# A change to a kernel

A Trainium2 kernel in raw Bass. Each change is traced through the code before it is run; then its result is given, and at the end why.

## The inputs

The reference program's inputs, by name, type and shape:

~~~text
r_ds_input: float32 [2048, 13]
r_sp_input: int32 [2048, 26]
L0_rec_emb_tables: float32 [26, 12500, 32]
L0_rec_lin_tables: float32 [26, 12500, 1]
L0_rec_lin_w: float32 [1, 13]
L0_rec_lin_b: float32 [1]
L0_rec_w1: float32 [256, 45]
L0_rec_b1: float32 [256]
L0_rec_w2: float32 [128, 256]
L0_rec_b2: float32 [128]
L0_rec_fw: float32 [1, 128]
L0_rec_fb: float32 [1]
~~~

## The kernel

This version passes the check below. Parts that the changes do not touch are left out, as marked.

~~~python
import itertools
import concourse.bass as bass
from concourse import mybir
from contextlib import ExitStack
def build_deep_fm(nc, dense_rows, dense_cols, first, sparse, cols, table, tabs, w1x, w2t, b2c, fwc, linw, out):
    fp32 = mybir.dt.float32
    bf16 = mybir.dt.bfloat16
    fp16 = mybir.dt.float16
    f32r = mybir.dt.float32r
    i32 = mybir.dt.int32
    ALU = mybir.AluOpType
    ACT = mybir.ActivationFunctionType
    AX = mybir.AxisListType
    P = 128
    X, B = w1x.shape[0], dense_rows.shape[1]
    TILES = B // P
    F = sparse.shape[1] // TILES
    CATS = table.shape[0] // F
    W = table.shape[1]
    E = W - 1
    H1 = w1x.shape[1]
    H2 = w2t.shape[1]
    HC = H1 // P
    MMF = tabs.shape[0]
    J, CHUNKS = 14, 7
    CS = J * W
    TW = CHUNKS * CS
    assert tabs.shape[2] == TW
    TB = 4
    N = TB * P
    BLOCKS = TILES // TB
    SUMMED = MMF - 1
    A0, B0 = 2 * TB, TILES - 2
    PEF = [MMF if A0 <= t < A0 + TB or t >= B0 else SUMMED for t in range(TILES)]
    GF = [F - PEF[t] for t in range(TILES)]
    GMAX = max(GF)
    SQ, SUM, BOTH = slice(0, E), slice(E, 2 * E), slice(E, E + W)
    LIN = slice(2 * E, 2 * E + 1)
    X_PAIRS, X_LIN, X_DENSE = slice(0, E), slice(E, W), slice(W, X)
    X_SQ, X_END, X_LAST_LIN = slice(2 * E, 3 * E), slice(0, 3 * E), slice(3 * E, 3 * E + 1)
    X_GAP = slice(E, 2 * E)
    V = E + W
    D = linw.shape[1]
    RING = 4
    SLOTS = 3 * CHUNKS
    R = MMF * TILES
    FIRST_ACT = 2
    SINGLE = 5
    def casts_until(f, k):
        return CHUNKS * f + (k + 1 if f < MMF - 1 else min(k, SINGLE) + 1)
    MUL, SHIFT = 293, 12
    assert all(h * MUL >> SHIFT == h // J for h in range(J * CHUNKS))
    JOBS = [(f, b * TB) for f in range(SUMMED) for b in range(BLOCKS)] + [(SUMMED, A0), (SUMMED, B0)]
    NJ = len(JOBS)
    SIZE = [TB] * (NJ - 1) + [2]
    PAIR = [sum(SIZE[:j]) // 2 for j in range(NJ)]
    PAIRS = sum(SIZE) // 2
    CANDS = 3
    DVE_GATES = [3, 2, 2, 2, 2] + [3] * (NJ - 9) + [2] * 4
    ACT_GATES = [CHUNKS - n for n in DVE_GATES]
    DVE_UNTIL = [sum(DVE_GATES[:j]) for j in range(NJ + 1)]
    ACT_UNTIL = [sum(ACT_GATES[:j]) for j in range(NJ + 1)]
    FIRST_OF = [min(j for j, (g, t) in enumerate(JOBS) if g == f) for f in range(MMF)]
    SUMMED_OF = [JOBS.index((SUMMED - 1, b * TB)) for b in range(BLOCKS)]
    APART = [t for t in range(TILES) if PEF[t] > SUMMED]
    CHUNK_AT = {(FIRST_OF[f - 1] + c // 2, c % 2): (f, c) for f in range(1, MMF - 1) for c in range(CHUNKS)}
    LAST_AT = {(FIRST_OF[MMF - 2] + c // 4, c % 4): c for c in range(SINGLE)}
    LAST_CAST = FIRST_OF[MMF - 2] + 2
    TILE_AT = {2 * t + 2: t for t in range(TILES - 5)}
    TILE_AT[NJ - 7] = TILES - 5
    TILE_IN = {NJ - 4: TILES - 4, NJ - 3: TILES - 3}
    LAST = TILES - 1
    SPLIT = GF[LAST] - 5
    END_PARTS = [range(SPLIT, GF[LAST] - 2), range(GF[LAST] - 2, GF[LAST] - 1), range(GF[LAST] - 1, GF[LAST])]
    def gathered_until(t):
        return 16 * sum(GF[u] for u in range(t % RING, t + 1, RING))
    def codes_until(j):
        return 16 * (j // 3 + (j % 3 == 2))
    TURN, L1A, L1B, L2, L3 = range(5)
    AT = {(0, 6): TURN, (1, 6): L1A, (2, 2): L1B, (3, 0): L2, (3, 5): L3}
    GROUPS = [range(0, TB), range(TB, 2 * TB), range(B0 - 2, B0), range(A0, A0 + TB), range(B0, B0 + 1), range(B0 + 1, TILES)]
    PAIR_G, A_G, E_G, F_G = range(2, 6)
    HIDDEN = {SUMMED_OF[0] + 2: 0, SUMMED_OF[1] + 2: 1}
    AT_A = {(2, 3): TURN, (2, 6): L1A, (3, 1): L1B, (3, 4): L2}
    HALVES = (0, 4)
    AHEAD = 400
    LET_OF = [[30, 30, 30, 440, 40, 40, 40, 340]] + [[135, 101] * TB] * (NJ - 5) + [[175] * 8, [175] * 8, [150] * 8, [280] * 4]
    LET = [0] + list(itertools.accumulate(itertools.chain.from_iterable(LET_OF)))
    assert len(LET) == 1 + sum(SIZE) * len(HALVES)
    assert AHEAD + LET[-1] > 100 * sum(GF)
    def begun_until(n):
        return min(h for h in range(len(LET)) if AHEAD + LET[h] > 100 * n)
    COLS = [slice(g[0] % TB * P, g[-1] % TB * P + P) for g in GROUPS]
    SAMPLES = [slice(g[0] * P, g[-1] * P + P) for g in GROUPS]
    codes_dram = nc.dram_tensor("codes_dram", (R, P), fp16).ap()
    ctx = ExitStack()
    with ctx:
        def sb(name, shape, dt=fp32):
            return ctx.enter_context(nc.sbuf_tensor(name, shape, dt))
        def pb(name, shape, dt=fp32):
            return ctx.enter_context(nc.psum_tensor(name, shape, dt))
        def sem(name):
            return ctx.enter_context(nc.semaphore(name))
# ... lines 104 to 134 left out
        sub_of = sb("sub_of", [P, TILES * MMF])
        sub_i = sb("sub_i", [P, J], i32)
        sub_id = sb("sub_id", [P, J])
        mask = sb("mask", [P, TILES, MMF, J], fp16)
        masked = [sb(f"masked{k}", [P, 2, CS]) for k in range(2)]
        picks = sb("picks", [P, TILES, MMF, W])
        pick_sq = sb("pick_sq", [P, TILES, MMF, E])
        pick_sums = sb("pick_sums", [P, TILES, V])
        last_picks = sb("last_picks", [P, len(APART), V])
        ident = sb("ident", [P, P])
        ident16 = sb("ident16", [P, P], fp16)
        x_and_y = sb("x_and_y", [3 * E + 1, B])
        xT = x_and_y[0:X, :]
        y = x_and_y[2 * E:2 * E + 1, 0:2 * N].rearrange("p (k n) -> p k n", k=2)
        w1_sb = sb("w1_sb", [3 * E, H1])
        w2_sb = sb("w2_sb", [P, HC, H2])
        b2_sb = sb("b2_sb", [H2, 1])
        fw_sb = sb("fw_sb", [H2, 1])
        linw_sb = sb("linw_sb", [P, D])
        dense_sb = sb("dense_sb", [P, TILES, D])
        dense_lin = sb("dense_lin", [P, TILES])
        h1 = sb("h1", [P, HC, N])
        h2 = sb("h2", [P, N])
        sum_sq = sb("sum_sq", [2 * E, N])
        cand = [pb(f"cand{k}", [P, 2, N]) for k in range(CANDS)]
        bank_a = pb("bank_a", [P, N])
        bank_b = pb("bank_b", [P, N])
        end = [cand[(PAIRS + k) % CANDS] for k in range(2)]
        TOTAL = [bank_b, bank_b, bank_b, bank_a, bank_b, bank_b]
# ... lines 164 to 166 left out
        YP = [bank_b, bank_b, bank_b, end[1][:, 1, :], bank_a, bank_a]
# ... lines 168 to 175 left out
        codes_in = [sem(f"codes_in{k}") for k in range(3)]
        made_ids = sem("made_ids")
        made_idle = sem("made_idle")
        made_ident = sem("made_ident")
        consts_made = sem("consts_made")
        idx_step = sem("idx_step")
        idx_set = sem("idx_set")
        col_step = sem("col_step")
        sub_step = sem("sub_step")
        mask_made = sem("mask_made")
        gaps_cleared = sem("gaps_cleared")
        w1_scaled = sem("w1_scaled")
        high_made = sem("high_made")
        high_shown = sem("high_shown")
        low_made = sem("low_made")
        key_spread = sem("key_spread")
        key_copied = sem("key_copied")
        distance_made = sem("distance_made")
        dve_gates = sem("dve_gates")
# ... lines 195 to 211 left out
        folded = sem("folded")
# ... lines 213 to 221 left out
        y_made = sem("y_made")
        stored = [sem(f"stored{k}") for k in range(2)]
        block = ctx.enter_context(nc.Block(no_gpsimd_drain=True))
        @block.sync
        def _(sp):
            sp.dma_start(first_raw[:, :], first).then_inc(first_idx_in, 16)
            for c in range(CHUNKS):
                sp.dma_start(stage[:, c * CS:(c + 1) * CS], tabs[0, :, c * CS:(c + 1) * CS]).then_inc(first_in[c], 16)
                if c == 1:
                    sp.dma_start(col_raw[:, :], cols).then_inc(cols_in, 16)
            sp.dma_start(idx_raw[:, :], sparse).then_inc(idx_in, 16)
            sp.wait_ge(gaps_cleared, 2)
            sp.dma_start(xT[X_DENSE, :], dense_rows).then_inc(weights_in, 16)
            sp.dma_start(w1_sb[0:X, :], w1x).then_inc(weights_in, 16)
            sp.dma_start(w2_sb[:, :, :], w2t.rearrange("(c p) n -> p c n", p=P)).then_inc(weights_in, 16)
            sp.dma_start(b2_sb[:, :], b2c).then_inc(weights_in, 16)
            sp.dma_start(fw_sb[:, :], fwc).then_inc(weights_in, 16)
            sp.dma_start(linw_sb[:, :], linw).then_inc(weights_in, 16)
            sp.dma_start(dense_sb[:, :, :].rearrange("p t d -> p (t d)"), dense_cols).then_inc(weights_in, 16)
            sp.wait_ge(col_step, 8)
            sp.dma_start(codes_dram, col_code[:, :]).then_inc(codes_out, 16)
            sp.wait_ge(codes_out, 16)
            def load_codes(j):
                f, t = JOBS[j]
                src = codes_dram[f * TILES + t:f * TILES + t + SIZE[j], :].rearrange("t p -> (t p)")
                sp.dma_start(codes[j % 3][:, 0:SIZE[j] * P],
                             src.unsqueeze(0).broadcast_to([P, SIZE[j] * P])).then_inc(codes_in[j % 3], 16)
            for j in range(2, 4):
                load_codes(j)
            for f in range(1, MMF):
                sp.wait_ge(low_made, casts_until(f - 1, CHUNKS - 1))
                sp.dma_start(stage[:, :], tabs[f, :, :]).then_inc(stage_in, 16)
                for j in range(FIRST_OF[f - 1] + 4, min(FIRST_OF[f] + 4, NJ)):
                    sp.wait_ge(distance_made, ACT_UNTIL[j - 2])
                    if j > 4:
                        sp.wait_ge(key_copied, j - 4)
                    load_codes(j)
            for m in range(len(GROUPS)):
                sp.wait_ge(y_made, m + 1)
                sp.dma_start(out[SAMPLES[m], :].rearrange("n o -> o n"), y[:, m % 2, COLS[m]]).then_inc(stored[m % 2], 16)
            sp.wait_ge(stored[0], 16 * 3)
            sp.wait_ge(stored[1], 16 * 3)
        @block.gpsimd
        def _(pool):
            pool.iota(field_base[:, :], pattern=[[CATS, F]], base=0, channel_multiplier=0).then_inc(made_ids, 1)
            pool.iota(key_i[:, 0, :], pattern=[[P, CHUNKS]], base=0, channel_multiplier=1).then_inc(made_ids, 1)
            pool.iota(key_i[:, 1, :], pattern=[[-P, CHUNKS]], base=0, channel_multiplier=-1).then_inc(made_ids, 1)
            pool.iota(sub_i[:, :], pattern=[[1, J]], base=0, channel_multiplier=0).then_inc(made_ids, 1)
            pool.memset(ident[:, :], 0.0).then_inc(made_ident, 1)
# ... lines 271 to 293 left out
        def _(dve):
            def first_rows():
# ... lines 296 to 300 left out
                nc.vector.scalar_tensor_tensor(row_idx[:, 0:F], first_wrap[:, 0:F], 0, field_base[:, :], ALU.max,
                                               ALU.add).then_inc(idx_set, 1)
                nc.vector.tensor_scalar(key_cat[:, :], first_wrap[:, F:], 0, None, ALU.max).then_inc(key_step, 1)
                dve.wait_ge(key_step, 3)
                nc.vector.tensor_scalar(key_hi[:, :], key_cat[:, :], 7, None, ALU.arith_shift_right).then_inc(key_step, 1)
                nc.vector.tensor_scalar(key_lo[:, :], key_cat[:, :], P - 1, None, ALU.bitwise_and).then_inc(key_step, 1)
                dve.wait_ge(key_step, 5)
# ... lines 308 to 313 left out
            def other_rows():
                nc.vector.tensor_scalar(idx_wrap[:, :], idx_raw[:, :], 0, CATS, ALU.is_lt, ALU.mult).then_inc(idx_step, 1)
                dve.wait_ge(idx_step, 1)
                nc.vector.scalar_tensor_tensor(idx_wrap[:, :], idx_raw[:, :], CATS - 1, idx_wrap[:, :], ALU.min,
                                               ALU.add).then_inc(idx_step, 1)
                dve.wait_ge(idx_step, 2)
                nc.vector.scalar_tensor_tensor(
                    row_idx[:, F:].rearrange("p (t f) -> p t f", f=F), idx_wrap[:, F:].rearrange("p (t f) -> p t f", f=F),
                    0, field_base[:, :].unsqueeze(1).broadcast_to([P, TILES - 1, F]), ALU.max, ALU.add).then_inc(idx_set, 1)
            def find_codes(part):
                if part == 0:
# ... lines 325 to 329 left out
                    dve.wait_ge(col_step, 2)
                    nc.vector.tensor_scalar(col_raw[:, :], col_wrap[:, :], 0, None, ALU.max).then_inc(col_step, 1)
                    dve.wait_ge(col_step, 3)
                    nc.vector.tensor_scalar(col_hi[:, :], col_raw[:, :], 7, None, ALU.arith_shift_right).then_inc(col_step, 1)
                else:
                    nc.vector.tensor_scalar(col_wrap[:, :], col_raw[:, :], P - 1, None, ALU.bitwise_and).then_inc(col_step, 1)
                    dve.wait_ge(col_step, 5)
                    nc.vector.tensor_scalar(col_hi[:, :], col_hi[:, :], MUL, None, ALU.mult).then_inc(col_step, 1)
                    dve.wait_ge(col_step, 6)
                    nc.vector.tensor_scalar(col_raw[:, :], col_hi[:, :], SHIFT, None, ALU.arith_shift_right).then_inc(col_step, 1)
                    dve.wait_ge(col_step, 7)
                    nc.vector.scalar_tensor_tensor(col_code[:, :], col_raw[:, :], P, col_wrap[:, :], ALU.mult,
                                                   ALU.add).then_inc(col_step, 1)
            def find_subs():
                nc.vector.tensor_scalar(sub_hi[:, :].rearrange("p (t f) -> p t f", f=MMF),
                                        idx_wrap[:, :].rearrange("p (t f) -> p t f", f=F)[:, :, 0:MMF], 0, None,
                                        ALU.max).then_inc(sub_step, 1)
                dve.wait_ge(sub_step, 1)
                nc.vector.tensor_scalar(sub_hi[:, :], sub_hi[:, :], 7, None, ALU.arith_shift_right).then_inc(sub_step, 1)
                dve.wait_ge(sub_step, 2)
                nc.vector.tensor_scalar(sub_work[:, :], sub_hi[:, :], MUL, None, ALU.mult).then_inc(sub_step, 1)
                dve.wait_ge(sub_step, 3)
                nc.vector.tensor_scalar(sub_work[:, :], sub_work[:, :], SHIFT, None,
                                        ALU.arith_shift_right).then_inc(sub_step, 1)
                dve.wait_ge(sub_step, 4)
                nc.vector.scalar_tensor_tensor(sub_of[:, :], sub_work[:, :], -J, sub_hi[:, :], ALU.mult,
                                               ALU.add).then_inc(sub_step, 1)
            def make_mask(b):
                t = slice(b * TB, (b + 1) * TB)
                c = slice(b * TB * MMF, (b + 1) * TB * MMF)
                nc.vector.tensor_tensor(mask[:, t, :, :].rearrange("p t f s -> p (t f) s"),
                                        sub_of[:, c].unsqueeze(2).broadcast_to([P, TB * MMF, J]),
                                        sub_id[:, :].unsqueeze(1).broadcast_to([P, TB * MMF, J]),
                                        ALU.is_equal).then_inc(mask_made, 1)
            def make_gates(j, k0, k1):
                if j < 2:
                    dve.wait_ge(key_spread, 2 * j + 1)
                else:
                    dve.wait_ge(key_copied, j - 1)
                for k in range(k0, k1):
                    g = j * CHUNKS + k
                    if g >= SLOTS:
                        dve.wait_ge(gates_used, g - SLOTS + 1)
                    nc.vector.tensor_scalar(gates[:, g % SLOTS, 0:SIZE[j] * P], bank_a[:, 0:SIZE[j] * P], key_of[:, k:k + 1], None,
                                            ALU.is_equal).then_inc(dve_gates, 1)
            def low_piece(f, c0, c1):
                dve.wait_ge(high_made, casts_until(f, c1 - 1))
                nc.vector.tensor_tensor(low[f % 2][:, c0:c1, :].rearrange("p c m -> p (c m)"),
                                        stage[:, c0 * CS:c1 * CS],
                                        high[f % 2][:, c0:c1, :].rearrange("p c m -> p (c m)"),
                                        ALU.subtract).then_inc(low_made, 1)
            def low_chunk(f, c):
                dve.wait_ge(high_shown, (f - 1) * CHUNKS + c + 1)
                nc.vector.tensor_tensor(low[f % 2][:, c, :], stage[:, c * CS:(c + 1) * CS], bank_b[:, 0:CS],
                                        ALU.subtract).then_inc(low_made, 1)
            def pick(j, h):
                f, t = JOBS[j][0], JOBS[j][1] + 2 * h
                p = PAIR[j] + h
                if h == 0:
                    dve.wait_ge(half_matched, j + 1)
                else:
                    dve.wait_ge(gates_used, (j + 1) * CHUNKS)
                if p >= 2:
                    dve.wait_ge(pick_summed, p - 1)
                dve.wait_ge(mask_made, t // TB + 1)
                nc.vector.tensor_tensor(masked[p % 2][:, :, :].rearrange("p t (s w) -> p t s w", w=W),
                                        cand[p % CANDS][:, :, 0:CS].rearrange("p t (s w) -> p t s w", w=W),
                                        mask[:, t:t + 2, f, :].unsqueeze(3).broadcast_to([P, 2, J, W]),
                                        ALU.mult).then_inc(picked, 1)
                dve.wait_ge(picked, p + 1)
                to = picks[:, t:t + 2, f, :]
                if f == SUMMED:
                    to = last_picks[:, APART.index(t):APART.index(t) + 2, BOTH]
                nc.vector.tensor_reduce(to, masked[p % 2][:, :, :].rearrange("p t (s w) -> p t w s", w=W),
                                        AX.X, ALU.add).then_inc(pick_summed, 1)
            def pick_last(i):
                p, t = PAIRS - 1, B0 + i
                if i == 0:
                    dve.wait_ge(first_matched, 1)
                else:
                    dve.wait_ge(gates_used, NJ * CHUNKS)
                dve.wait_ge(pick_summed, p - 1)
                nc.vector.tensor_tensor(masked[p % 2][:, i, :].rearrange("p (s w) -> p s w", w=W),
                                        cand[p % CANDS][:, i, 0:CS].rearrange("p (s w) -> p s w", w=W),
                                        mask[:, t, SUMMED, :].unsqueeze(2).broadcast_to([P, J, W]),
                                        ALU.mult).then_inc(picked, 1)
                dve.wait_ge(picked, p + 1 + i)
                nc.vector.tensor_reduce(last_picks[:, TB + i, BOTH], masked[p % 2][:, i, :].rearrange("p (s w) -> p w s", w=W),
                                        AX.X, ALU.add).then_inc(pick_summed, 1)
            def sum_dense():
                dve.wait_ge(weights_in, 16 * 7)
                nc.vector.tensor_tensor(dense_sb[:, :, :], dense_sb[:, :, :],
                                        linw_sb[:, :].unsqueeze(1).broadcast_to([P, TILES, D]),
                                        ALU.mult).then_inc(dense_summed, 1)
                dve.wait_ge(dense_summed, 1)
                nc.vector.tensor_reduce(dense_lin[:, :], dense_sb[:, :, :], AX.X, ALU.add).then_inc(dense_summed, 1)
            def sum_picks(b, i0, i1, parts):
                c = slice(b * TB + i0, b * TB + i1)
                dve.wait_ge(pick_summed, 2 * (SUMMED_OF[b] + 1))
                dve.wait_ge(reduced, 2 * min(b * TB + TB, B0))
                nc.vector.tensor_reduce(pick_sums[:, c, BOTH], picks[:, c, 0:parts, :].rearrange("p t f w -> p t w f"),
                                        AX.X, ALU.add).then_inc(picks_reduced, 1)
            def add_dense(b, n):
                c = slice(b * TB, (b + 1) * TB)
                dve.wait_ge(dense_summed, 2)
                dve.wait_ge(picks_reduced, n)
                nc.vector.tensor_tensor(pick_sums[:, c, V - 1], pick_sums[:, c, V - 1], dense_lin[:, c],
                                        ALU.add).then_inc(lin_added, 1)
            def sum_pick_squares(b, i0, i1, parts, n):
                c = slice(b * TB + i0, b * TB + i1)
                dve.wait_ge(picks_squared, n)
                nc.vector.tensor_reduce(pick_sums[:, c, SQ], pick_sq[:, c, 0:parts, :].rearrange("p t f e -> p t e f"),
                                        AX.X, ALU.add).then_inc(picks_reduced, 1)
            def sum_rows(t, n, f0, f1, to, to_sq):
                nc.vector.tensor_reduce(to, rows[t % RING][:, f0 * W:f1 * W]
                                        .rearrange("p (f w) -> p w f", w=W), AX.X, ALU.add).then_inc(reduced, 1)
                dve.wait_ge(squared, n + 1)
                nc.vector.tensor_reduce(to_sq, squares[:, f0 * E:f1 * E]
                                        .rearrange("p (f e) -> p e f", e=E), AX.X, ALU.add).then_inc(reduced, 1)
            def sum_tile(t):
                dve.wait_ge(gathered[t % RING], gathered_until(t))
                sum_rows(t, t, 0, GF[t], picks[:, t, SUMMED, :], pick_sq[:, t, SUMMED, :])
            def make_x(m):
                w = COLS[m]
                dve.wait_ge(sums_squared, m + 1)
                nc.vector.tensor_tensor(xT[X_PAIRS, SAMPLES[m]], sum_sq[SUM, w], TOTAL[m][SQ, w], ALU.subtract).then_inc(x_made, 1)
            def copy_sums(m):
                dve.wait_ge(folded, m + 1)
                nc.vector.tensor_copy(x_and_y[X_SQ, SAMPLES[m]], TOTAL[m][SQ, COLS[m]]).then_inc(x_made, 1)
                nc.vector.tensor_copy(x_and_y[X_LAST_LIN, SAMPLES[m]], TOTAL[m][LIN, COLS[m]]).then_inc(lin_copied, 1)
            def relu1(m, c):
                w = COLS[m]
                dve.wait_ge(h1_done, m * HC + c + 1)
                nc.vector.tensor_scalar(h1[:, c, w], (H1A, H1B)[c][m][:, w], 0.0, None, ALU.max).then_inc(h1_made[c], 1)
            def add_lin(m):
                w = COLS[m]
                dve.wait_ge(y_done, m + 1)
                dve.wait_ge(lin_copied, m + 1)
                if m >= 2:
                    dve.wait_ge(stored[m % 2], 16 * (m // 2))
                nc.vector.tensor_tensor(y[:, m % 2, w], YP[m][0:1, w], xT[X_LIN, SAMPLES[m]],
                                        ALU.add).then_inc(y_summed, 1)
            nc.vector.memset(idle[:, :], 0.0).then_inc(made_idle, 1)
            nc.vector.memset(x_and_y[X_GAP, SAMPLES[F_G]], 0.0).then_inc(gaps_cleared, 1)
            nc.vector.memset(w1_sb[X_GAP, :], 0.0).then_inc(gaps_cleared, 1)
            dve.wait_ge(made_ids, 4)
            nc.vector.tensor_copy(key_of[:, :], key_i[:, 0, :]).then_inc(consts_made, 1)
            nc.vector.tensor_copy(minus_key[:, :], key_i[:, 1, :]).then_inc(consts_made, 1)
            nc.vector.memset(one[:, :], 1.0).then_inc(consts_made, 1)
            dve.wait_ge(made_ident, 2)
            nc.vector.tensor_copy(ident16[:, :], ident[:, :]).then_inc(consts_made, 1)
            dve.wait_ge(first_idx_in, 16)
            first_rows()
            dve.wait_ge(consts_made, 4)
            low_piece(0, 0, 1)
            make_gates(0, 0, 2)
# ... lines 486 to 491 left out
            for k in range(4, CHUNKS):
                low_piece(0, k, k + 1)
            make_gates(1, 0, DVE_GATES[1])
            dve.wait_ge(idx_in, 16)
            other_rows()
            nc.vector.tensor_copy(sub_id[:, :], sub_i[:, :]).then_inc(consts_made, 1)
            find_subs()
            dve.wait_ge(consts_made, 5)
            dve.wait_ge(sub_step, 5)
            make_mask(0)
            for j in range(NJ - 2):
                pick(j, 0)
                if (j, 0) in LAST_AT:
                    low_chunk(MMF - 1, LAST_AT[j, 0])
                if j - 1 in SUMMED_OF:
                    b = SUMMED_OF.index(j - 1)
                    sum_pick_squares(b, 0, TB, MMF, b + 1)
                if (j, 0) in CHUNK_AT and CHUNK_AT[j, 0][1] == CHUNKS - 1:
                    low_chunk(*CHUNK_AT[j, 0])
# ... lines 511 to 517 left out
                if j == NJ - 3:
                    sum_tile(TILE_IN[j])
                if j in HIDDEN:
                    add_lin(HIDDEN[j])
                pick(j, 1)
                if (j, 1) in CHUNK_AT:
                    low_chunk(*CHUNK_AT[j, 1])
                if (j, 2) in LAST_AT:
                    low_chunk(MMF - 1, LAST_AT[j, 2])
                if j < BLOCKS - 1:
                    make_mask(j + 1)
                if j + 1 in HIDDEN:
                    make_x(HIDDEN[j + 1])
                if j in SUMMED_OF[:-1]:
                    b = SUMMED_OF.index(j)
                    sum_picks(b, 0, TB, MMF)
                    add_dense(b, 2 * b + 1)
                if (j, 3) in LAST_AT:
                    low_chunk(MMF - 1, LAST_AT[j, 3])
                if j == LAST_CAST:
                    low_piece(MMF - 1, SINGLE, CHUNKS)
                if j in TILE_AT:
                    sum_tile(TILE_AT[j])
                if j == 5:
                    dve.wait_ge(weights_in, 16 * 7)
                    nc.vector.tensor_scalar(w1_sb[X_SQ, :], w1_sb[X_PAIRS, :], -0.5, None, ALU.mult).then_inc(w1_scaled, 1)
                    nc.vector.tensor_scalar(w1_sb[X_PAIRS, :], w1_sb[X_PAIRS, :], 0.5, None, ALU.mult).then_inc(w1_scaled, 1)
                    sum_dense()
            sum_picks(BLOCKS - 1, 0, 2, MMF)
            sum_picks(BLOCKS - 1, 2, TB, SUMMED)
# ... lines 548 to 567 left out
        def _(act):
            def high_piece(f, c0, c1):
                nc.scalar.copy(high[f % 2][:, c0:c1, :].rearrange("p c m -> p (c m)"),
                               stage[:, c0 * CS:c1 * CS]).then_inc(high_made, 1)
            def high_chunk(f, c):
                if c == 0:
                    act.wait_ge(stage_in, 16 * f)
                    if f >= 2:
                        act.wait_ge(gates_used, FIRST_OF[f - 1] * CHUNKS)
                high_piece(f, c, c + 1)
                act.wait_ge(high_made, casts_until(f, c))
                act.wait_ge(low_made, casts_until(f, c) - 1)
                nc.scalar.copy(bank_b[:, 0:CS], high[f % 2][:, c, :]).then_inc(high_shown, 1)
            def copy_keys(j):
                act.wait_ge(codes_in[j % 3], codes_until(j))
                act.wait_ge(dve_gates, DVE_UNTIL[j])
                nc.scalar.copy(bank_a[:, 0:SIZE[j] * P], codes[j % 3][:, 0:SIZE[j] * P]).then_inc(key_copied, 1)
            def measure(j, k):
                c = DVE_GATES[j] + k
                keys = bank_b if j < 2 else codes[j % 3]
                nc.scalar.activation(distance[:, k, 0:SIZE[j] * P], keys[:, 0:SIZE[j] * P], ACT.Square,
                                     bias=minus_key[:, c:c + 1]).then_inc(distance_made, 1)
            def clip(j, k):
                g = j * CHUNKS + DVE_GATES[j] + k
                act.wait_ge(distance_made, ACT_UNTIL[j] + k + 1)
                if g >= SLOTS:
                    act.wait_ge(gates_used, g - SLOTS + 1)
                nc.scalar.activation(gates[:, g % SLOTS, 0:SIZE[j] * P], distance[:, k, 0:SIZE[j] * P], ACT.Relu, bias=one[:, 0:1],
                                     scale=-1.0).then_inc(act_gates, 1)
            def make_gates(j, k0, k1):
                act.wait_ge(act_gates, ACT_UNTIL[j - 1] + min(k1, ACT_GATES[j - 1]))
                for k in range(k0, k1):
                    measure(j, k)
                for k in range(k0, k1):
                    clip(j, k)
            def square_picks(b, i0, i1):
                c = slice(b * TB + i0, b * TB + i1)
                act.wait_ge(pick_summed, 2 * (SUMMED_OF[b] + 1))
                nc.scalar.activation(pick_sq[:, c, 0:SUMMED, :], picks[:, c, 0:SUMMED, 0:E],
                                     ACT.Square).then_inc(picks_squared, 1)
            def square_last(i0, i1):
                act.wait_ge(pick_summed, PAIRS - 3 + i1 // 2 if i1 <= TB else PAIRS - 1 + i1 - TB)
                nc.scalar.activation(last_picks[:, i0:i1, SQ], last_picks[:, i0:i1, SUM],
                                     ACT.Square).then_inc(last_squared, 1)
            def square_rows(t, at, f0, f1):
                if at >= 1:
                    act.wait_ge(reduced, 2 * at)
                nc.scalar.activation(
                    squares[:, f0 * E:f1 * E].rearrange("p (f e) -> p f e", e=E),
                    rows[t % RING][:, f0 * W:f1 * W].rearrange("p (f w) -> p f w", w=W)[:, :, 0:E],
                    ACT.Square).then_inc(squared, 1)
            def square_tile(t):
                act.wait_ge(gathered[t % RING], gathered_until(t))
                square_rows(t, t, 0, GF[t])
            def square_sums(m):
                w = COLS[m]
                act.wait_ge(folded, m + 1)
                if m >= 1:
                    act.wait_ge(x_made, m)
                nc.scalar.activation(sum_sq[SUM, w], TOTAL[m][SUM, w], ACT.Square).then_inc(sums_squared, 1)
                if m < F_G:
                    nc.scalar.copy(xT[X_LIN, SAMPLES[m]], TOTAL[m][LIN, w]).then_inc(lin_copied, 1)
            def relu1(m, c):
                w = COLS[m]
                act.wait_ge(h1_done, m * HC + c + 1)
                nc.scalar.activation(h1[:, c, w], (H1A, H1B)[c][m][:, w], ACT.Relu).then_inc(h1_made[c], 1)
            def relu2(m):
                w = COLS[m]
                act.wait_ge(h2_done, m + 1)
                nc.scalar.activation(h2[:, w], H2P[m][:, w], ACT.Relu, bias=b2_sb[:, 0:1]).then_inc(h2_made, 1)
            def sigmoid(m):
                w = COLS[m]
                act.wait_ge(y_summed, m + 1)
                nc.scalar.activation(y[:, m % 2, w], y[:, m % 2, w], ACT.Sigmoid).then_inc(y_made, 1)
            def square_end(part):
                f = slice(END_PARTS[part][0] - SPLIT, END_PARTS[part][-1] + 1 - SPLIT)
                act.wait_ge(gathered_end[part], 16 * len(END_PARTS[part]))
                nc.scalar.activation(end_rows[:, f, SQ], end_rows[:, f, SUM], ACT.Square).then_inc(end_squared, 1)
            def square_last_sums(m):
                act.wait_ge(folded, m + 1)
                nc.scalar.activation(x_and_y[X_PAIRS, SAMPLES[m]], TOTAL[m][SUM, COLS[m]], ACT.Square).then_inc(sums_squared, 1)
            def last_sigmoid(m):
                w = COLS[m]
                act.wait_ge(y_done, m + 1)
                act.wait_ge(stored[m % 2], 16 * (m // 2))
                nc.scalar.activation(y[:, m % 2, w], YP[m][0:1, w], ACT.Sigmoid).then_inc(y_made, 1)
            def high_first(c):
                act.wait_ge(first_in[c], 16)
                high_piece(0, c, c + 1)
            high_first(0)
            act.wait_ge(consts_made, 4)
            act.wait_ge(key_spread, 2)
            measure(0, 0)
            high_first(1)
            high_first(2)
            for k in range(ACT_GATES[0]):
                if k + 1 < ACT_GATES[0]:
                    measure(0, k + 1)
                high_first(3 + k)
                clip(0, k)
            act.wait_ge(key_spread, 4)
            make_gates(1, 0, ACT_GATES[1])
            act.wait_ge(weights_in, 16 * 7)
            for j in range(NJ - 2):
                if j in HIDDEN:
                    square_sums(HIDDEN[j])
                copy_keys(j + 2)
                make_gates(j + 2, 0, FIRST_ACT)
                if (j, 0) in CHUNK_AT:
                    high_chunk(*CHUNK_AT[j, 0])
                if (j, 0) in LAST_AT:
                    high_chunk(MMF - 1, LAST_AT[j, 0])
                if j in HIDDEN:
                    relu1(HIDDEN[j], 0)
                if j - 1 in SUMMED_OF:
                    square_picks(SUMMED_OF.index(j - 1), 0, TB)
                if j in HIDDEN:
                    relu1(HIDDEN[j], 1)
                else:
                    make_gates(j + 2, FIRST_ACT, ACT_GATES[j + 2])
                for at in range(1, 4):
                    if (j, at) in LAST_AT:
                        high_chunk(MMF - 1, LAST_AT[j, at])
                if j == LAST_CAST:
                    high_piece(MMF - 1, SINGLE, CHUNKS)
                if (j, 1) in CHUNK_AT:
                    high_chunk(*CHUNK_AT[j, 1])
                if j in TILE_AT:
                    square_tile(TILE_AT[j])
                if j in TILE_IN:
                    square_tile(TILE_IN[j])
                if j in HIDDEN:
                    make_gates(j + 2, FIRST_ACT, ACT_GATES[j + 2])
                    relu2(HIDDEN[j])
# ... lines 702 to 708 left out
            square_last(0, 2)
            relu2(PAIR_G)
            square_last(2, TB)
            square_sums(A_G)
            sigmoid(PAIR_G)
            relu1(A_G, 0)
            square_last(TB, TB + 1)
            relu1(A_G, 1)
            square_sums(E_G)
            relu2(A_G)
            act.wait_ge(gathered[LAST % RING], gathered_until(LAST) - 16 * (GF[LAST] - SPLIT))
            square_rows(LAST, LAST, 0, SPLIT)
            relu1(E_G, 0)
            relu1(E_G, 1)
            square_last(TB + 1, TB + 2)
            square_end(0)
            square_end(1)
            sigmoid(A_G)
            relu2(E_G)
            square_end(2)
            square_last_sums(F_G)
            relu1(F_G, 0)
            sigmoid(E_G)
            relu2(F_G)
            last_sigmoid(F_G)
        @block.tensor
        def _(pe):
            def chunk(j, i, k):
                f = JOBS[j][0]
                g = j * CHUNKS + k
                if i == 0:
                    if k < DVE_GATES[j]:
                        pe.wait_ge(dve_gates, DVE_UNTIL[j] + k + 1)
                    else:
                        pe.wait_ge(act_gates, ACT_UNTIL[j] + (k - DVE_GATES[j]) + 1)
                    if j == FIRST_OF[f] and (f < MMF - 1 or k <= SINGLE):
                        pe.wait_ge(low_made, casts_until(f, k))
                to = cand[(PAIR[j] + i // 2) % CANDS][:, i % 2, 0:CS]
                gate = gates[:, g % SLOTS, i * P:(i + 1) * P]
                first = nc.tensor.matmul(to, gate, high[f % 2][:, k, :], start=(k == 0), stop=False)
                if k in HALVES:
                    first.then_inc(half_tile_begun, 1)
                last = nc.tensor.matmul(to, gate, low[f % 2][:, k, :], start=False, stop=(k == CHUNKS - 1))
                if i == SIZE[j] - 1:
                    last.then_inc(gates_used, 1)
# ... lines 754 to 757 left out
            def turn(m, t, parts=()):
                last = turn_picks(m, t, not parts and t not in APART)
                if t in APART:
                    last = turn_last_picks(m, t, not parts)
                for at in parts:
                    last = turn_rows(m, t, at, at == parts[-1])
                return last
            def turn_picks(m, t, end_of=False):
                c = slice(t % TB * P, (t % TB + 1) * P)
                return nc.tensor.matmul(TOTAL[m][0:V, c], pick_sums[:, t, :], ident[:, :], start=True, stop=end_of)
            def turn_last_picks(m, t, end_of):
                c = slice(t % TB * P, (t % TB + 1) * P)
                i = APART.index(t)
                pe.wait_ge(last_squared, i // 2 + 1 if i < TB else i - TB + 3)
                return nc.tensor.matmul(TOTAL[m][0:V, c], last_picks[:, i, :], ident[:, :], start=False, stop=end_of)
            def turn_rows(m, t, at, end_of):
                c = slice(t % TB * P, (t % TB + 1) * P)
                pe.wait_ge(reduced, 2 * (B0 + at) + 2)
                return nc.tensor.matmul(TOTAL[m][0:V, c], sums[:, at, :], ident[:, :], start=False, stop=end_of)
            def layer1(m, k):
                w = COLS[m]
                pe.wait_ge(x_made, m + 1)
                if m == F_G:
                    pe.wait_ge(sums_squared, m + 1)
                elif k == 0:
                    pe.wait_ge(lin_copied, m + 1)
                elif H1A[m] is H1B[m]:
                    pe.wait_ge(h1_made[0], m + 1)
                x = X_END if m == F_G else slice(0, X)
                nc.tensor.matmul((H1A, H1B)[k][m][:, w], w1_sb[x, k * P:(k + 1) * P], x_and_y[x, SAMPLES[m]], start=True,
                                 stop=True).then_inc(h1_done, 1)
            def layer2(m):
                w = COLS[m]
                if H1A[m] is H1B[m]:
                    pe.wait_ge(h1_made[1], m + 1)
                for k in range(HC):
                    pe.wait_ge(h1_made[k], m + 1)
                    last = nc.tensor.matmul(H2P[m][:, w], w2_sb[:, k, :], h1[:, k, w], start=(k == 0), stop=(k == HC - 1))
                last.then_inc(h2_done, 1)
            def layer3(m):
                w = COLS[m]
                pe.wait_ge(h2_made, m + 1)
                nc.tensor.matmul(YP[m][0:1, w], fw_sb[:, :], h2[:, w], start=(m < F_G), stop=True).then_inc(y_done, 1)
            def linear(m):
                pe.wait_ge(y_summed, m)
                pe.wait_ge(lin_copied, m + 1)
                nc.tensor.matmul(YP[m][0:1, COLS[m]], one[X_LAST_LIN, :], x_and_y[X_LAST_LIN, SAMPLES[m]], start=True, stop=False,
                                 tile_position=(3 * E, 0))
            def turn_group(m, reductions, dense):
                pe.wait_ge(y_summed, m)
                pe.wait_ge(picks_reduced, reductions)
                pe.wait_ge(lin_added, dense)
                for t in GROUPS[m]:
                    last = turn(m, t)
                last.then_inc(folded, 1)
            spare = cand[(PAIRS - 1) % CANDS][:, 0, :]
            def idle_products(count):
                for n in range(count):
                    nc.tensor.matmul(spare, idle[:, 0:P], idle[:, :], start=True, stop=True)
            pe.wait_ge(made_idle, 1)
            idle_products(7)
            def spread_keys(j, bank):
                for t in range(TB):
                    last = nc.tensor.matmul(bank[:, t * P:(t + 1) * P],
                                            key_code[:, j * TB + t:j * TB + t + 1].broadcast_to([P, P]), ident16[:, :],
                                            start=True, stop=True)
                last.then_inc(key_spread, 1)
            pe.wait_ge(consts_made, 4)
            pe.wait_ge(key_step, 8)
            spread_keys(0, bank_a)
# ... lines 828 to 837 left out
            for j in range(1, NJ - 1):
                for i in range(TB):
                    p = PAIR[j] + i // 2
                    if i % 2 == 0 and p >= CANDS:
                        pe.wait_ge(picked, p - CANDS + 1)
                    for k in range(CHUNKS):
                        chunk(j, i, k)
                        if j in HIDDEN and (i, k) in AT:
                            m, step = HIDDEN[j], AT[i, k]
                            if step == TURN:
                                pe.wait_ge(weights_in, 16 * 7)
                                pe.wait_ge(w1_scaled, 2)
                                turn_group(m, 2 * m + 2, m + 1)
                            elif step == L2:
                                layer2(m)
                            elif step == L3:
                                layer3(m)
                            else:
                                layer1(m, step - L1A)
                        elif j == NJ - 2 and (i, k) in AT_A:
                            step = AT_A[i, k]
                            if step == TURN:
# ... lines 860 to 884 left out
            pe.wait_ge(y_summed, PAIR_G + 1)
            pe.wait_ge(picks_reduced, 2 * BLOCKS + 2)
            turn(E_G, B0, (0,)).then_inc(folded, 1)
            chunk(j, 1, 2)
# ... lines 889 to 898 left out
            pe.wait_ge(picked, PAIRS)
            idle_products(1)
            for part in range(len(END_PARTS)):
                pe.wait_ge(end_squared, part + 1)
                for g in END_PARTS[part]:
                    last = nc.tensor.matmul(TOTAL[F_G][0:V, COLS[F_G]], end_rows[:, g - SPLIT, :], ident[:, :],
                                            start=False, stop=(g == GF[LAST] - 1))
            last.then_inc(folded, 1)
            layer3(E_G)
            idle_products(1)
            layer1(F_G, 0)
            layer1(F_G, 1)
            linear(F_G)
            layer2(F_G)
            idle_products(1)
            layer3(F_G)
def kernel(r_ds_input, r_sp_input, L0_rec_emb_tables, L0_rec_lin_tables, L0_rec_lin_w, L0_rec_lin_b,
           L0_rec_w1, L0_rec_b1, L0_rec_w2, L0_rec_b2, L0_rec_fw, L0_rec_fb):
    import numpy as np
    import concourse.bacc as bacc
    from concourse.bass_utils import run_bass_kernel_spmd
    ds, sp, emb, lin, lin_w, lin_b, w1, b1, w2, b2, fw, fb = (np.asarray(a) for a in (
        r_ds_input, r_sp_input, L0_rec_emb_tables, L0_rec_lin_tables, L0_rec_lin_w, L0_rec_lin_b,
        L0_rec_w1, L0_rec_b1, L0_rec_w2, L0_rec_b2, L0_rec_fw, L0_rec_fb))
    B = sp.shape[0]
    F, C, E = emb.shape
    H1, H2 = w1.shape[0], w2.shape[0]
    P, M = 128, 8
    J, CHUNKS = 14, 7
    zero = np.zeros((1, H1), w1.dtype)
    both = np.concatenate([emb, lin], axis=2)
    def by_lo(a):
        m, c, w = a.shape
        a = np.concatenate([a, np.zeros((m, CHUNKS * J * P - c, w), a.dtype)], axis=1)
        return np.ascontiguousarray(a.reshape(m, CHUNKS, J, P, w).transpose(0, 3, 1, 2, 4)).reshape(m, P, CHUNKS * J * w)
    arrays = {
        "dense_rows": np.concatenate([np.ascontiguousarray(ds.T), np.ones((1, B), ds.dtype)], axis=0),
        "dense_cols": np.ascontiguousarray(np.concatenate([ds, np.ones((B, 2), ds.dtype)], axis=1)
                                           .reshape(B // P, P, -1).transpose(1, 0, 2)).reshape(P, -1),
        "first": np.concatenate([sp[:P], np.ascontiguousarray(sp[:, 0].reshape(B // P, P).T)], axis=1),
        "sparse": np.ascontiguousarray(sp.reshape(B // P, P, F).transpose(1, 0, 2)).reshape(P, (B // P) * F),
        "cols": np.ascontiguousarray(sp[:, :M].T).reshape(M * (B // P), P),
        "table": both.reshape(F * C, E + 1),
        "tabs": by_lo(both[:M]),
        "w1x": np.concatenate([w1.T[:E], zero, w1.T[E:], b1.reshape(1, H1)], axis=0),
        "w2t": np.ascontiguousarray(w2.T),
        "b2c": b2.reshape(H2, 1),
        "fwc": fw.reshape(H2, 1),
        "linw": np.ascontiguousarray(np.broadcast_to(
            np.concatenate([lin_w.reshape(-1), lin_b.reshape(1), fb.reshape(1)]), (P, lin_w.size + 2))),
    }
    nc = bacc.Bacc("TRN2", target_bir_lowering=False, num_devices=1)
    aps = [nc.dram_tensor(n, a.shape, mybir.dt.from_np(a.dtype), kind="ExternalInput").ap()
           for n, a in arrays.items()]
    out = nc.dram_tensor("out", (ds.shape[0], 1), mybir.dt.float32, kind="ExternalOutput").ap()
    build_deep_fm(nc, *aps, out)
    return run_bass_kernel_spmd(nc, [arrays], core_ids=[0]).results[0]["out"]
~~~

## The check

Each version is built for the chip and then run in the instruction-level simulator with its race detector on. The run must end, and the outputs must be finite and agree with the reference within bounds. A version can fail by a data race, a semaphore race, a deadlock, NaN or inf, wrong values, a read of memory that it has not written, or a refusal by the build. The simulator fills memory that was never written with NaN and refuses most reads of bytes that still belong to an earlier tile.

## Change 1, to the kernel above

~~~diff
--- before.py
+++ after.py
@@ -45,9 +45,8 @@
     SLOTS = 3 * CHUNKS
     R = MMF * TILES
     FIRST_ACT = 2
-    SINGLE = 5
     def casts_until(f, k):
-        return CHUNKS * f + (k + 1 if f < MMF - 1 else min(k, SINGLE) + 1)
+        return CHUNKS * f + k + 1
     MUL, SHIFT = 293, 12
     assert all(h * MUL >> SHIFT == h // J for h in range(J * CHUNKS))
     JOBS = [(f, b * TB) for f in range(SUMMED) for b in range(BLOCKS)] + [(SUMMED, A0), (SUMMED, B0)]
@@ -64,8 +63,8 @@
     SUMMED_OF = [JOBS.index((SUMMED - 1, b * TB)) for b in range(BLOCKS)]
     APART = [t for t in range(TILES) if PEF[t] > SUMMED]
     CHUNK_AT = {(FIRST_OF[f - 1] + c // 2, c % 2): (f, c) for f in range(1, MMF - 1) for c in range(CHUNKS)}
-    LAST_AT = {(FIRST_OF[MMF - 2] + c // 4, c % 4): c for c in range(SINGLE)}
-    LAST_CAST = FIRST_OF[MMF - 2] + 2
+    LAST_AT = {(FIRST_OF[MMF - 2] + c // 4, c % 4): c for c in range(CHUNKS)}
+    MASK_CHUNK = [None] + [5] * (MMF - 2) + [5]
     TILE_AT = {2 * t + 2: t for t in range(TILES - 5)}
     TILE_AT[NJ - 7] = TILES - 5
     TILE_IN = {NJ - 4: TILES - 4, NJ - 3: TILES - 3}
@@ -146,6 +145,7 @@
         x_and_y = sb("x_and_y", [3 * E + 1, B])
         xT = x_and_y[0:X, :]
         y = x_and_y[2 * E:2 * E + 1, 0:2 * N].rearrange("p (k n) -> p k n", k=2)
+        y_last = x_and_y[2 * E:2 * E + 1, 2 * N:2 * N + P]
         w1_sb = sb("w1_sb", [3 * E, H1])
         w2_sb = sb("w2_sb", [P, HC, H2])
         b2_sb = sb("b2_sb", [H2, 1])
@@ -182,6 +182,7 @@
         idx_set = sem("idx_set")
         col_step = sem("col_step")
         sub_step = sem("sub_step")
+        subs_shown = sem("subs_shown")
         mask_made = sem("mask_made")
         gaps_cleared = sem("gaps_cleared")
         w1_scaled = sem("w1_scaled")
@@ -258,7 +259,8 @@
                     load_codes(j)
             for m in range(len(GROUPS)):
                 sp.wait_ge(y_made, m + 1)
-                sp.dma_start(out[SAMPLES[m], :].rearrange("n o -> o n"), y[:, m % 2, COLS[m]]).then_inc(stored[m % 2], 16)
+                sp.dma_start(out[SAMPLES[m], :].rearrange("n o -> o n"),
+                             y_last if m == F_G else y[:, m % 2, COLS[m]]).then_inc(stored[m % 2], 16)
             sp.wait_ge(stored[0], 16 * 3)
             sp.wait_ge(stored[1], 16 * 3)
         @block.gpsimd
@@ -354,12 +356,10 @@
                 dve.wait_ge(sub_step, 4)
                 nc.vector.scalar_tensor_tensor(sub_of[:, :], sub_work[:, :], -J, sub_hi[:, :], ALU.mult,
                                                ALU.add).then_inc(sub_step, 1)
-            def make_mask(b):
-                t = slice(b * TB, (b + 1) * TB)
-                c = slice(b * TB * MMF, (b + 1) * TB * MMF)
-                nc.vector.tensor_tensor(mask[:, t, :, :].rearrange("p t f s -> p (t f) s"),
-                                        sub_of[:, c].unsqueeze(2).broadcast_to([P, TB * MMF, J]),
-                                        sub_id[:, :].unsqueeze(1).broadcast_to([P, TB * MMF, J]),
+            def make_mask(f, ids):
+                nc.vector.tensor_tensor(mask[:, :, f, :], ids.unsqueeze(1).broadcast_to([P, TILES, J]),
+                                        sub_of[:, :].rearrange("p (t f) -> p t f", f=MMF)[:, :, f].unsqueeze(2)
+                                        .broadcast_to([P, TILES, J]),
                                         ALU.is_equal).then_inc(mask_made, 1)
             def make_gates(j, k0, k1):
                 if j < 2:
@@ -380,6 +380,9 @@
                                         ALU.subtract).then_inc(low_made, 1)
             def low_chunk(f, c):
                 dve.wait_ge(high_shown, (f - 1) * CHUNKS + c + 1)
+                if c == MASK_CHUNK[f]:
+                    dve.wait_ge(subs_shown, 1)
+                    make_mask(f, bank_b[:, CS:CS + J])
                 nc.vector.tensor_tensor(low[f % 2][:, c, :], stage[:, c * CS:(c + 1) * CS], bank_b[:, 0:CS],
                                         ALU.subtract).then_inc(low_made, 1)
             def pick(j, h):
@@ -391,7 +394,7 @@
                     dve.wait_ge(gates_used, (j + 1) * CHUNKS)
                 if p >= 2:
                     dve.wait_ge(pick_summed, p - 1)
-                dve.wait_ge(mask_made, t // TB + 1)
+                dve.wait_ge(mask_made, f + 1)
                 nc.vector.tensor_tensor(masked[p % 2][:, :, :].rearrange("p t (s w) -> p t s w", w=W),
                                         cand[p % CANDS][:, :, 0:CS].rearrange("p t (s w) -> p t s w", w=W),
                                         mask[:, t:t + 2, f, :].unsqueeze(3).broadcast_to([P, 2, J, W]),
@@ -409,6 +412,7 @@
                 else:
                     dve.wait_ge(gates_used, NJ * CHUNKS)
                 dve.wait_ge(pick_summed, p - 1)
+                dve.wait_ge(mask_made, MMF)
                 nc.vector.tensor_tensor(masked[p % 2][:, i, :].rearrange("p (s w) -> p s w", w=W),
                                         cand[p % CANDS][:, i, 0:CS].rearrange("p (s w) -> p s w", w=W),
                                         mask[:, t, SUMMED, :].unsqueeze(2).broadcast_to([P, J, W]),
@@ -498,7 +502,7 @@
             find_subs()
             dve.wait_ge(consts_made, 5)
             dve.wait_ge(sub_step, 5)
-            make_mask(0)
+            make_mask(0, sub_id[:, :])
             for j in range(NJ - 2):
                 pick(j, 0)
                 if (j, 0) in LAST_AT:
@@ -524,8 +528,6 @@
                     low_chunk(*CHUNK_AT[j, 1])
                 if (j, 2) in LAST_AT:
                     low_chunk(MMF - 1, LAST_AT[j, 2])
-                if j < BLOCKS - 1:
-                    make_mask(j + 1)
                 if j + 1 in HIDDEN:
                     make_x(HIDDEN[j + 1])
                 if j in SUMMED_OF[:-1]:
@@ -534,8 +536,6 @@
                     add_dense(b, 2 * b + 1)
                 if (j, 3) in LAST_AT:
                     low_chunk(MMF - 1, LAST_AT[j, 3])
-                if j == LAST_CAST:
-                    low_piece(MMF - 1, SINGLE, CHUNKS)
                 if j in TILE_AT:
                     sum_tile(TILE_AT[j])
                 if j == 5:
@@ -649,8 +649,7 @@
             def last_sigmoid(m):
                 w = COLS[m]
                 act.wait_ge(y_done, m + 1)
-                act.wait_ge(stored[m % 2], 16 * (m // 2))
-                nc.scalar.activation(y[:, m % 2, w], YP[m][0:1, w], ACT.Sigmoid).then_inc(y_made, 1)
+                nc.scalar.activation(y_last, YP[m][0:1, w], ACT.Sigmoid).then_inc(y_made, 1)
             def high_first(c):
                 act.wait_ge(first_in[c], 16)
                 high_piece(0, c, c + 1)
@@ -667,6 +666,8 @@
                 clip(0, k)
             act.wait_ge(key_spread, 4)
             make_gates(1, 0, ACT_GATES[1])
+            act.wait_ge(consts_made, 5)
+            nc.scalar.copy(bank_b[:, CS:CS + J], sub_id[:, :]).then_inc(subs_shown, 1)
             act.wait_ge(weights_in, 16 * 7)
             for j in range(NJ - 2):
                 if j in HIDDEN:
@@ -688,8 +689,6 @@
                 for at in range(1, 4):
                     if (j, at) in LAST_AT:
                         high_chunk(MMF - 1, LAST_AT[j, at])
-                if j == LAST_CAST:
-                    high_piece(MMF - 1, SINGLE, CHUNKS)
                 if (j, 1) in CHUNK_AT:
                     high_chunk(*CHUNK_AT[j, 1])
                 if j in TILE_AT:
@@ -715,19 +714,19 @@
             square_last(TB, TB + 1)
             relu1(A_G, 1)
             square_sums(E_G)
-            relu2(A_G)
             act.wait_ge(gathered[LAST % RING], gathered_until(LAST) - 16 * (GF[LAST] - SPLIT))
             square_rows(LAST, LAST, 0, SPLIT)
+            relu2(A_G)
             relu1(E_G, 0)
             relu1(E_G, 1)
-            square_last(TB + 1, TB + 2)
             square_end(0)
             square_end(1)
-            sigmoid(A_G)
+            square_last(TB + 1, TB + 2)
+            square_end(2)
             relu2(E_G)
-            square_end(2)
             square_last_sums(F_G)
             relu1(F_G, 0)
+            sigmoid(A_G)
             sigmoid(E_G)
             relu2(F_G)
             last_sigmoid(F_G)
@@ -741,7 +740,7 @@
                         pe.wait_ge(dve_gates, DVE_UNTIL[j] + k + 1)
                     else:
                         pe.wait_ge(act_gates, ACT_UNTIL[j] + (k - DVE_GATES[j]) + 1)
-                    if j == FIRST_OF[f] and (f < MMF - 1 or k <= SINGLE):
+                    if j == FIRST_OF[f]:
                         pe.wait_ge(low_made, casts_until(f, k))
                 to = cand[(PAIR[j] + i // 2) % CANDS][:, i % 2, 0:CS]
                 gate = gates[:, g % SLOTS, i * P:(i + 1) * P]
@@ -905,12 +904,10 @@
                                             start=False, stop=(g == GF[LAST] - 1))
             last.then_inc(folded, 1)
             layer3(E_G)
-            idle_products(1)
             layer1(F_G, 0)
             layer1(F_G, 1)
+            layer2(F_G)
             linear(F_G)
-            layer2(F_G)
-            idle_products(1)
             layer3(F_G)
 def kernel(r_ds_input, r_sp_input, L0_rec_emb_tables, L0_rec_lin_tables, L0_rec_lin_w, L0_rec_lin_b,
            L0_rec_w1, L0_rec_b1, L0_rec_w2, L0_rec_b2, L0_rec_fw, L0_rec_fb):
~~~

### Trace

1. Hunks in order.
- `SINGLE` goes; `casts_until` becomes 7f+k+1 (counts of `high_made`, `low_made`).
- `LAST_AT` covers all 7 chunks; `LAST_CAST` goes; `MASK_CHUNK` is added.
- `y_last`: a view of `x_and_y` row 2E, columns 1024:1152. `subs_shown`: a new semaphore.
- The SP store of F_G reads `y_last`.
- `make_mask(f, ids)` now makes one field for all tiles; in `low_chunk` it reads `bank_b[:, CS:CS+J]`.
- `pick` waits `mask_made` f+1, `pick_last` waits MMF; the calls of `make_mask(j + 1)` go.
- `low_piece` and `high_piece` of the last two chunks go.
- `last_sigmoid` writes `y_last` and drops its `stored` wait.
- ACT copies `sub_id` into `bank_b`.
- The ACT tail is reordered; `chunk` loses its SINGLE condition; the PE tail moves `linear` and drops two idle products.

2. Sizes. `tile_position=(3 * E, 0)` needs a row start of 0/32/64/96, and 3E+1 rows must fit in 128 partitions, so E=32 fits: W=33, CS=462, CS+J=476, inside the 512 columns of bank_b. M=8 gives MMF=8, SUMMED=7. The groups and the `LET` assertion fit TILES=16: BLOCKS=4, NJ=30, FIRST_OF[f]=4f up to f=6, FIRST_OF[7]=28, SUMMED_OF=[24,25,26,27], HIDDEN={26:0, 27:1}.

3. Counts. For f=7 there are now seven single casts on ACT and seven subtractions, so `high_made` and `low_made` end at 56. `casts_until(7,6)`=56, and `chunk` at j=28, k=6 waits for 56. SP uses only f-1≤6, where the value is unchanged. The counts agree.

4. Does the copy of `sub_id` overwrite keys still being read? Before it, `make_gates(1, ...)` on ACT reads bank_b in `measure`, and its last `clip` waits `distance_made` for the last of them. `key_spread` 4 has been waited for, so the PE writes are complete. `consts_made` 5 orders DVE's write of `sub_id`. The operand is fp32, which the Trainium skill allows for a ScalarE write to PSUM. This closes.

5. Do the fourteen columns survive? `high_chunk` writes only `bank_b[:, 0:CS]`. `low_chunk(f, 5)` runs `make_mask` after `high_shown`; the next ACT copy waits `low_made` for chunk 5, which DVE issues after the mask and completes later on its FIFO. So ACT and DVE alternate on the bank. For f=1..6, chunk 5 lies at j=4(f-1)+2, before `pick(4f, 0)`. `mask_made` grows by one per f, so f+1 names the right mask; f=0 comes from `sub_id` in SBUF. The next user of all 512 columns is PE's TOTAL[0]; that needs its own step.

6. Where do the last chunks fall? `LAST_AT` is (24,0)..(24,3) for c=0..3, then (25,0), (25,1), (25,2) for c=4, 5, 6. Formerly c=5 and 6 went through `low_piece`, reading `stage` and `high` and never touching bank_b. Now each is an ACT write of bank_b and a DVE read of it, c=5 with the mask read too.

7. Who writes bank_b next? `TOTAL[0]` is bank_b. At j=26, (i,k)=(0,6) is TURN: `turn_group(0, 2, 1)`, whose `turn_picks` writes `TOTAL[0][0:V, c]` for four tiles, columns 0:512 and partitions 0:65, with start=True. Question: is that ordered after chunks 5 and 6?

8. Its waits: `y_summed` 0, `weights_in`, `w1_scaled` 2 (job 5), `picks_reduced` 2, `lin_added` 1. On DVE, `sum_picks(0)` at the end of j=24 gives `picks_reduced`=1, and `add_dense(0, 1)` gives `lin_added`=1. At j=25 the order is `pick(25, 0)`, `low_chunk(7, 4)`, `sum_pick_squares(0, ..., 1)`, which gives `picks_reduced`=2. Only then come `pick(25, 1)` and, by `if (j, 2) in LAST_AT`, `low_chunk(7, 6)`. The DVE call for (j,1) is in omitted lines, so chunk 5's place need not be assumed; chunk 6 is printed after the second increment.

9. The ACT side: `sum_pick_squares` needs `picks_squared` 1. At j=25 ACT issues `high_chunk(7, 4)`, then `square_picks(0, 0, 4)`, and afterwards, in `for at in range(1, 4)`, `high_chunk(7, 5)` and `high_chunk(7, 6)`. So `picks_squared` does not cover those two copies into bank_b either.

10. Might another wait of PE before that turn cover them? `chunk(26, 0, k)` waits for job 26 gates. ACT makes those in its iteration j=24 (`make_gates(j + 2, ...)`, 24 not in HIDDEN). DVE starts with gates 0 and 1 ahead; `copy_keys(27)` in ACT's j=25 waits `DVE_UNTIL[27]`, so job 26's DVE gates precede ACT's j=25 `high_chunk`s. Neither set waits for chunk 6. At i=0, p=PAIR[26]=52, and PE waits `picked` ≥ 50, the multiply of `pick(24, 1)`. The `low_made` wait applies only at j=FIRST_OF[f], and 26 is not one. `chunk` is partly left out, but its printed waits end here. Nothing found orders chunk 6 before the turn.

11. Could timing keep them apart? `pick(25, 1)` waits `gates_used` 182, the end of PE's job 25. From there DVE has a multiply, a reduction and the chunk 6 subtraction, while PE has fourteen matmuls and then the turn; nothing joins the two. The Trainium skill's PSUM page warns that TensorE writing and another engine accessing one bank and quadrant collide without arbitration. Before the change the last bank_b chunk was c=4, ahead of `picks_reduced`=2 on DVE; that order is what the two new chunks lose.

12. Remaining places. `y_last` sits in row 64, columns 1024:1152. `y` uses columns 0:1024, and `X_SQ` is consumed by `X_END` only at F_G, columns 1920:2048. Row 64 is therefore a separate range, and SP waits `y_made` 6 before reading it. The drop of the `stored` wait is sound.

13. ACT tail: `sigmoid(A_G)` now follows `relu1(F_G, 0)`, which needs `layer1(F_G, 0)`; that waits `x_made` and `sums_squared`, not `y_made`. `add_lin(E_G)` waits `stored[0]` 32, which groups 0 and 2 give. No printed cycle appears. H1A, H1B and H2P are left out, so the bank use of `layer2` before `linear` stays undecided.

14. Weighing: counts, mask, new view and seed copy hold. The fault is PE's turn of group 0 into bank_b at job 26 against ACT's copy and DVE's read of chunk 6 there, possibly chunk 5 and the mask read as well. A race report is forecast first; stale or overwritten values in `low` would be the secondary form.

Verdict before the run: it fails with a data race (chance of passing: 14 in 100).

### Result

The version failed with a data race.

~~~text
PsumBankConflict: PSUM bank conflict (core 0): Activation WRITE(bank_b) and the earlier PE WRITE(bank_b) both use PSUM bank 7, partitions 0-31, and nothing orders them: the earlier instruction is PE instruction #1499 and engine Activation is only synchronized with PE instructions through #1453.
Prior Instruction I-5384 :  PE Matmult out=[dt.float32@bank_b_set+384:[[512, 65], [1, 128]]] in=[dt.float32@ident_set:[[128, 128], [1, 128]], dt.float32@pick_sums_set+195:[[1040, 128], [1, 65]]] start_tensor_calc=True stop_tensor_calc=True tile_size=(128, 128) tile_position=(0, 0)  update:S[folded]++1
Current Instruction I-3430 : ACT TensorCopy wait:S[low_made]>=54 out=[dt.float32@bank_b_set:[[512, 128], [1, 462]]] in=[dt.float32r@high1_set+2310:[[3234, 128], [1, 462]]]  update:S[high_shown]++1
~~~

## Trying a fix

Steps 6 to 10 found this fault. The message names chunk 5: `low_made` 54 is `casts_until(7, 5)` - 1, and 2310 is 5 × 462. PE #1499 is the last matmul of `turn_group(0, 2, 1)`. That turn needs a wait covering chunks 5 and 6.

~~~diff
--- before.py
+++ after.py
@@ -847,4 +847,5 @@
                                 pe.wait_ge(weights_in, 16 * 7)
                                 pe.wait_ge(w1_scaled, 2)
+                                pe.wait_ge(low_made, MMF * CHUNKS)
                                 turn_group(m, 2 * m + 2, m + 1)
                             elif step == L2:
~~~

Count 56 follows DVE's last read of bank_b, which follows ACT's last copy and the mask read. A deadlock is unlikely: chunk 6 needs job 25's gates, already used, and both engines issue it before anything that waits for `folded` 1. The remaining risk is a fault hidden until now in the reordered tail, above all `layer2(F_G)` ahead of `linear(F_G)`, whose banks are partly left out. The pass is likely but not certain. Chance of passing: 80 in 100.

The patched version passed the check.

The pass confirms that the turn lacked a wait for table 7's last chunks; the patched version was not run on a chip. It cures the fault: 56 is the smallest count that covers chunk 6's read. Given up is the freedom of PE to go on in job 26 before that subtraction. Sending chunks 5 and 6 past the bank again would also need table 7's mask made elsewhere, for instance at an earlier chunk or from `sub_id` as for f=0, since `MASK_CHUNK` ties it to chunk 5 in `low_chunk`; that was not run, and it takes back part of the change. In the forecast, "DVE's last read of bank_b" holds only up to the turn: `make_x(0)` reads `TOTAL[0]` later. The forecast of no deadlock rested partly on left-out lines of DVE's loop, which come before its chunk 6; the pass settles it for the simulator.

## Why change 1 failed

The rule is in the Trainium skill's PSUM page: two engines must not use one bank and quadrant at the same time, and software has to order them. Before the change, chunk 4 was the last through the bank, and its subtraction stood ahead of the reduction that the turn waits for. On a chip, overlapping accesses raise `PSUM_COLLISION`, and a late copy overwrites the totals that `square_sums(0)` reads (not run).

The trace in hindsight. Steps 6 to 10 decided it. Steps 8, 10 and 14 leaned on chunk 6 because DVE's call for chunk 5 is in left-out lines, though ACT's copy of chunk 5 is fully printed, and step 9 included it. Recounted and found right: NJ 30, CS 462, 56 casts, `picked` 50, `gates_used` 182, fourteen matmuls. Step 10 rested partly on left-out `chunk` lines; the message settles that ACT and PE are unordered there. The pass of the patched version settles for the simulator step 13's doubt about the tail's banks.

To carry over. When extra trips of a loop are routed through a shared PSUM bank, find the next use of the same bank and quadrants by another engine, read or write, and check that it is ordered after the last added trip on every other engine using them, since the old wait may cover only the earlier last trip.
